# A change to a kernel

A Trainium2 kernel in Tile for eight cores. Each change is traced through the code before it is run; then its result is given, and at the end why.

## The inputs

From the reference program:

~~~python
kernel_name = 'mk_adaln_d1_jaxref_r4_3e8f2e'
~~~

The reference program's inputs, by name, type and shape, before any split over the cores:

~~~text
L0_attn_x: bfloat16 [4, 512, 512]
L0_attn_Wxproj: bfloat16 [257, 512]
L0_attn_Winproj: bfloat16 [128, 512]
L0_attn_Woutproj: bfloat16 [512, 128]
L0_attn_conv_w: bfloat16 [512, 1, 4]
L0_attn_conv_b: bfloat16 [512]
L0_attn_A_log: bfloat16 [128]
L0_attn_D: bfloat16 [512]
L0_ffn_w_router: bfloat16 [2, 512]
L0_ffn_w_fc: bfloat16 [2, 2048, 512]
L0_ffn_w_proj: bfloat16 [2, 512, 2048]
L0_c: bfloat16 [4, 512]
L0_wmod: bfloat16 [512, 3072]
~~~

## The kernel

This version passes the check below. Parts that the changes do not touch are left out, as marked.

~~~python
import numpy as np
import concourse.bass as bass
import concourse.tile as tile
from concourse import mybir
from concourse.kernels.custom_comms.mesh import tile_mesh_alltoall_device
from concourse.libnrt import PhysicalAddress, get_dma_mask_from_physical
F32 = mybir.dt.float32
BF16 = mybir.dt.bfloat16
F16 = mybir.dt.float16
I32 = mybir.dt.int32
AF = mybir.ActivationFunctionType
ALU = mybir.AluOpType
ET = mybir.EngineType
L, D, S, H = 512, 512, 128, 2048
T = 256
DT = D // 128
HT = H // 128
BLK = 32
NS = 256 + BLK
NC = 384
XB = 128 - BLK
EPS = 1e-5
HM_SCALE = 1.0 / 64
PIECES = ((0, 2, 0, 256), (0, 1, 256, 512), (1, 2, 256, 512))
def input_shard_spec():
    b = ("core_a", "core_b")
    return {"L0_attn_x": (b, None, None), "L0_wmod": (None, b + ("hbm",))}
def kernel(tc, ins, outs):
# ... lines 29 to 34 left out
    w_r, w_fc, w_pj = g("ffn_w_router"), g("ffn_w_fc"), g("ffn_w_proj")
    V, A, G, P, SP = nc.vector, nc.scalar, nc.gpsimd, nc.tensor, nc.sync
# ... lines 37 to 40 left out
    ):
        def psum(shape, dt=F32, name="ps"):
            return ps.tile(shape, dt, tag="bank", name=name)
        def st(shape, dt, name):
            return sb.tile(shape, dt, name=name)
        res = [st([128, j1 - j0, hi - lo], BF16, f"res{i}") for i, (j0, j1, lo, hi) in enumerate(PIECES)]
        every = [st([128, 8, j1 - j0, hi - lo], BF16, f"every{i}") for i, (j0, j1, lo, hi) in enumerate(PIECES)]
        with tc.manual_schedule(), nc.allow_non_contiguous_dma(reason="tiny vectors"):
# ... lines 49 to 64 left out
            ROWS = ((0, 0, 4, Wx[2 * S].rearrange("(k p) -> k p", p=128)),
# ... lines 66 to 72 left out
            def row_load(i):
                t, lo, hi, src = ROWS[i]
                SP.dma_start(out=rows[t][lo:hi, :], in_=src)
            def to_vecs(t):
                n = rows[t].shape[0]
                pt = psum([128, 12], BF16, "pvec")
                P.transpose(pt[:, 0:n], rows[t][:], idb[0:n, 0:n])
                return lambda: V.tensor_copy(vecs[t][:], pt[:, 0:n])
# ... lines 81 to 99 left out
            def wf_load(e, lo, hi):
                SP.dma_start_transpose(out=wfT[:, e, :, lo:hi], in_=w_fc[e, lo:hi, :])
            def wpc(e, ht, lo, hi):
                return wpT[lo // 256][:, e, ht, lo % 256:(hi - 1) % 256 + 1]
            def wp_load(e, lo, hi):
                SP.dma_start_transpose(out=wpT[lo // 256][:, e, :, lo % 256:(hi - 1) % 256 + 1], in_=w_pj[e, lo:hi, :])
# ... lines 106 to 130 left out
            R = st([128, DT, 4], F16, "R")
# ... lines 132 to 137 left out
            po = [psum([128, D], F32, f"po{j}") for j in range(2)]
            def warmup(n, pt=po[1]):
                for i in range(n):
                    P.matmul(pt[:], warm[:, 0:128], warm[:], start=True, stop=True, skip_group_check=True)
# ... lines 142 to 149 left out
            def taps(d, eng=V, ks=range(4)):
                for k in ks:
                    eng.tensor_scalar(dk[d][:, k, :], id16[:], cwf[:, d, k:k + 1], None, ALU.mult)
            cwf = st([128, DT, 4], F32, "cwf")
            A.copy(cwf[:], cw[:])
            def taps_a(d, ks):
                for k in ks:
                    A.activation(dk[d][:, k, :], id16[:], AF.Copy, scale=cwf[:, d, k:k + 1])
# ... lines 158 to 162 left out
            def tri_j(j):
                V.tensor_scalar(tri[:, j, :], id16[:], nst[:, j:j + 1], None, ALU.mult)
                V.tensor_add(tri[:, j, :], tri[:, j, :], trc[:])
# ... lines 166 to 177 left out
            for m in range(3):
                for k in range(DT):
                    P.matmul(pm[:, m, :], wsh[:, k, m * 128:(m + 1) * 128], sc[:, :, k], start=k == 0, stop=k == DT - 1)
            xT = st([128, DT, T], BF16, "xT")
            ptx = psum([128, DT, T], BF16, "ptx")
            for d in range(DT):
                for j in range(2):
                    P.transpose(ptx[:, d, j * 128:(j + 1) * 128], xo[:, j, d * 128:(d + 1) * 128], idb[:])
            vec0 = to_vecs(0)
            warmup(6)
# ... lines 188 to 192 left out
            wf_load(0, 640, 1152)
            n16 = st([128, 2, D], F16, "n16")
            nq = st([3, D], F16, "nq")
            mv1 = st([128, 2, 2], F32, "mv1")
            rs1 = st([128, 2], F32, "rs1")
            rsq = st([3, 1], F32, "rsq")
            V.bn_stats(st6[:, 0, :], xo[:, 0, :])
            V.bn_aggr(mv1[:, 0, :], st6[:, 0, :])
            vec0()
            V.bn_stats(st6[:, 1, :], xo[:, 1, :])
            V.bn_aggr(mv1[:, 1, :], st6[:, 1, :])
            def rstd(o, var, n=128):
                A.activation(o, var, AF.Ln, bias=eps_t[0:n, :])
                A.activation(o, o, AF.Exp, scale=-0.5)
            rstd(rsq[:], mvq[:, 1:2], 3)
            rstd(rs1[:, 0:1], mv1[:, 0, 1:2])
# ... lines 209 to 212 left out
            ca1 = st([128, 4], F32, "ca1")
            V.tensor_scalar(ca1[:], ca_, 1.0, None, ALU.add)
            V.tensor_scalar(n16[:, 1, :], xo[:, 1, :], mv1[:, 1, 0:1], rs1[:, 1:2], ALU.subtract, ALU.mult)
            taps(3, G, (0, 1))
            wdr = st([128, DT, 128], BF16, "wdr")
            G.tensor_copy(wdr[:], wd.unsqueeze(2).to_broadcast([128, DT, 128]))
            taps(3, G, (2, 3))
            ptt = [psum([128, 2, T], F16, f"tp{i}") for i in range(2)]
            for j in range(2):
                for d in range(DT):
                    P.transpose(ptt[d % 2][:, d // 2, j * 128:(j + 1) * 128], n16[:, j, d * 128:(d + 1) * 128], id16[:])
            ptq = psum([128, DT, 4], F16, "tpq")
            for d in range(DT):
                P.transpose(ptq[:, d, 0:3], nq[:, d * 128:(d + 1) * 128], id16[0:3, 0:3])
            caf = st([128, 4], F32, "caf")
            V.tensor_scalar(caf[:], ca_, 1.0, flag, ALU.add, ALU.mult)
            saf = st([128, 4], F32, "saf")
            V.tensor_scalar(saf[:], sa_, flag, None, ALU.mult)
            hTa = st([128, DT, T + 4], F16, "hT")
            for d in range(DT):
                o, i = hTa[:, d, 3:3 + T], ptt[d % 2][:, d // 2, :]
                if d % 2 == 0:
                    V.tensor_scalar(o, i, ca1[:, d:d + 1], sa_[:, d:d + 1], ALU.mult, ALU.add)
                else:
                    A.activation(o, i, AF.Identity, scale=ca1[:, d:d + 1], bias=sa_[:, d:d + 1])
            hq = st([128, DT, 3], F32, "hq")
            V.tensor_mul(hq[:], ptq[:, :, 0:3], caf[:].unsqueeze(2).to_broadcast([128, DT, 3]))
            V.tensor_add(hTa[:, :, 0:3], hq[:], saf[:].unsqueeze(2).to_broadcast([128, DT, 3]))
            wdc = st([128, DT], F32, "wdc")
            G.tensor_sub(wdc[:], wrc[:, 1, :], wrc[:, 0, :])
            sb1 = st([128, 8], F32, "sb1")
            G.tensor_copy(sb1[:, 0:4], sb_)
            G.tensor_scalar(sb1[:, 4:8], cb_, 1.0, None, ALU.add)
            wrp = st([128, DT], F32, "wrp")
            G.tensor_mul(wrp[:], sb1[:, 4:8], wdc[:])
            G.tensor_copy(R[:, :, 0], wrp[:])
            G.tensor_sub(R[:, :, 1], wrp[:], R[:, :, 0])
            junk4 = st([128, DT], F32, "junk4")
            G.tensor_mul(junk4[:], sb1[:, 0:4], wdc[:])
            gsrc = modc.rearrange("p (x y) -> p x y", y=12)[:, :, 8:12]
            g2 = st([128, 2, 4], F32, "g2")
            gab = st([128, 2, 4], F32, "gab")
            gtmp = st([128, 2, 4], F32, "gtmp")
            V.tensor_scalar(g2[:], gsrc, 2.0, None, ALU.mult)
            V.tensor_scalar(gab[:], gsrc, 0.0, 0.5, ALU.is_ge, ALU.subtract)
            V.scalar_tensor_tensor(gtmp[:], g2[:], -1.0, g2[:], ALU.mult, ALU.max)
            V.scalar_tensor_tensor(gab[:], gtmp[:], 0.5, gab[:], ALU.max, ALU.mult)
            ga, gcl = gab[:, 0, :], gab[:, 1, :]
            to_vecs(1)()
            a_neg = st([128, 1], F32, "a_neg")
            A.activation(a_neg[:], al, AF.Exp)
            taps(1)
            V.tensor_scalar(a_neg[:], a_neg[:], -1.0, None, ALU.mult)
            gas = st([128, DT], F32, "gas")
            G.tensor_scalar(gas[:], ga, 1.0 / HM_SCALE, None, ALU.mult)
            dg = st([128, DT], F32, "dg")
            G.tensor_mul(dg[:], ga, dv)
            wog = st([128, DT, S], F16, "wog")
            for d in range(DT):
                G.tensor_scalar(wog[:, d, :], wo[:, d, :], gas[:, d:d + 1], None, ALU.mult)
            RD32 = st([128, DT, 2], F32, "RD32")
            RD = st([128, DT, 4], F16, "RD")
            G.tensor_mul(RD32[:, :, 0], wrp[:], dg[:])
            G.tensor_copy(RD32[:, :, 1], dg[:])
            G.tensor_copy(RD[:, :, 0::2], RD32[:])
            G.tensor_sub(RD[:, :, 1::2], RD32[:], RD[:, :, 0::2])
            xc = [st([128, T], F16, f"xc{d}") for d in range(DT)]
            pd = psum([128, T], F32, "pd")
            for d in range(DT):
                P.matmul(pd[:], wdr[:, d, :], hTa[:, d, 3:T + 3], start=d == 0, stop=d == DT - 1)
            u = st([128, T], F32, "u")
            A.activation(u[:], pd[:], AF.Abs)
            A.activation(u[:], u[:], AF.Exp, scale=-1.0)
            A.activation(u[:], u[:], AF.Ln, bias=1.0)
            def conv(d):
                pt = psum([128, T], F32, "conv")
                for k in range(4):
                    P.matmul(pt[:], dk[d][:, k, :], hTa[:, d, k:k + T], start=k == 0, stop=k == 3)
                if d in (0, 3):
                    A.activation(xc[d][:], pt[:], AF.Identity, bias=cbf[:, d:d + 1])
                else:
                    V.tensor_scalar(xc[d][:], pt[:], cbf[:, d:d + 1], None, ALU.add)
            def proj(pt, w, i):
                for d in range(DT):
                    P.matmul(pt[:], w[:, d, :], i(d), start=d == 0, stop=d == DT - 1)
            own = lambda d: hTa[:, d, 3:T + 3]
            delta = st([128, T], F32, "delta")
            dA = st([128, T], F32, "dA")
            conv(0)
            conv(2)
            V.scalar_tensor_tensor(delta[:], pd[:], 0.0, u[:], ALU.max, ALU.add)
            conv(3)
            conv(1)
            A.activation(dA[:], delta[:], AF.Exp, scale=a_neg[:])
            dD = st([128, DT, 128], F16, "dD")
            for d in range(DT):
                A.activation(dD[:, d, :], id16[:], AF.Copy, scale=dg[:, d:d + 1])
            bup = st([128, T], F32, "bup")
            bu = st([128, T], F32, "bu")
# ... lines 312 to 315 left out
            px = psum([128, T], F32, "px")
            proj(px, winT[:], lambda d: xc[d][:])
            V.tensor_mul(bu[:], px[:], bup[:])
            V.tensor_tensor_scan(hs[:], dA[:], bu[:], 0.0, ALU.mult, ALU.add)
            hsend = st([128, 8, 1], F32, "hsend")
            hrecv = st([128, 8, 1], F32, "hrecv")
            V.tensor_scalar(hsend[:, :, 0], who[:, 0, 0:8], hs[:, T - 1:T], None, ALU.mult)
            tile_mesh_alltoall_device(tc, hrecv[:], hsend[:], replica_groups=[list(range(8))])
            wpn = st([128, H], BF16, "wpn")
            G.dma_start(out=wpn[:], in_=w_pj[0, 0:128, :])
            wf_load(0, 1152, 2048)
            wf_load(1, 0, 1024)
            wf_load(1, 1024, 2048)
            for p in ((0, 128, 256), (1, 0, 256), (0, 256, 512), (1, 256, 384), (1, 384, 512)):
                wp_load(*p)
            pC = psum([128, T], F32, "pC")
            proj(pC, wxT[:, :, S:2 * S], own)
            cum = st([128, T], F32, "cum")
            V.tensor_tensor_scan(cum[:], dA[:], zero[:], 1.0, ALU.mult, ALU.add)
            cs = st([128, T], F32, "cs")
            A.activation(cs[:], pC[:], AF.Copy, scale=HM_SCALE)
            A.copy(xT[:], ptx[:])
            hml = st([128, T], F32, "hml")
            cm = st([128, T], F32, "cm")
# ... lines 340 to 344 left out
            v0 = st([128, 4], F32, "v0")
            A.copy(v0[:], pv[:])
            v32 = st([128, 2], F32, "v32")
            V.tensor_add(v32[:], v0[:, 0::2], v0[:, 1::2])
            vv = st([128, 4], F16, "vv")
            V.tensor_copy(vv[:, 0::2], v32[:])
            V.tensor_sub(vv[:, 1::2], v32[:], vv[:, 0::2])
            sp_ = st([128, 2], F32, "sp_")
            junk5 = st([128, DT], F32, "junk5")
            A.activation(junk5[:], wrp[:], AF.Copy, accum_out=sp_[:, 0:1])
            A.activation(junk5[:], junk4[:], AF.Copy, accum_out=sp_[:, 1:2])
            for j in range(2):
                P.matmul(po[j][:], idb[:], xo[:, j, :], start=True, stop=False, skip_group_check=True)
            pw = psum([128, D], F16, "tpw")
            for d in range(DT):
                P.transpose(pw[:, d * 128:(d + 1) * 128], wog[:, d, :], id16[:])
            woT = st([128, D], F16, "woT")
            A.copy(woT[:], pw[:])
            def wf_group(d):
                pt = psum([128, 640], BF16, "tpwf")
                for n in range(5):
                    P.transpose(pt[:, n * 128:(n + 1) * 128], wfn[:, n, d * 128:(d + 1) * 128], idb[:])
                return lambda: A.copy(wfT[:, 0, d, 0:640], pt[:])
            wf0 = wf_group(0)
            wf1 = wf_group(1)
            pS = psum([128, 2], F32, "pS")
            P.matmul(pS[:], ones_f[:], sp_[:], start=True, stop=True)
            S01 = st([128, 2], F32, "S01")
            A.copy(S01[:], pS[:])
            S0n = st([128, 3], F32, "S0n")
            A.activation(S0n[:, 2:3], S01[:, 1:2], AF.Abs)
            wf0()
            G.tensor_mul(S0n[:, 0:1], S01[:, 1:2], S0n[:, 2:3])
            G.tensor_scalar(S0n[:, 1:2], S0n[:, 0:1], EPS, None, ALU.mult)
            G.tensor_scalar(S0n[:, 0:1], S0n[:, 0:1], -1.0, None, ALU.mult)
            for j in range(2):
                for d in range(DT):
                    P.matmul(po[j][:, d * 128:(d + 1) * 128], xc[d][:, j * 128:(j + 1) * 128], dD[:, d, :],
                             start=False, stop=False, skip_group_check=True)
            qm = psum([128, 2, 4], F32, "qm")
            for j in range(2):
                for d in range(DT):
                    P.matmul(qm[:, j, :], xT[:, d, j * 128:(j + 1) * 128], R[:, d, :], start=d + j == 0, stop=False,
                             skip_group_check=True)
                for d in range(DT):
                    P.matmul(qm[:, j, :], xc[d][:, j * 128:(j + 1) * 128], RD[:, d, :], start=False, stop=False,
                             skip_group_check=True)
            wf1()
            h0 = st([128, 1], F32, "h0")
            V.tensor_reduce(h0[:], hrecv[:, :, 0], mybir.AxisListType.X, ALU.add)
            hm = st([128, T], F16, "hm")
            for j in range(2):
                V.scalar_tensor_tensor(hm[:, j * 128:(j + 1) * 128], cm[:, j * 128:(j + 1) * 128], h0[:],
                                       hml[:, j * 128:(j + 1) * 128], ALU.mult, ALU.add)
            for j in range(2):
                P.matmul(qm[:, j, :], hm[:, j * 128:(j + 1) * 128], vv[:], start=False, stop=True, skip_group_check=True)
            for j in range(2):
                P.matmul(po[j][:], hm[:, j * 128:(j + 1) * 128], woT[:], start=False, stop=True, skip_group_check=True)
            def wp_group(i):
                pt = psum([128, 8, 128], BF16, "tpwp")
                for n in range(8):
                    P.transpose(pt[:, n, :], wpn[:, (i * 8 + n) * 128:(i * 8 + n + 1) * 128], idb[:])
                return lambda: A.copy(wpT[0][:, 0, i * 8:i * 8 + 8, 0:128], pt[:])
            wf2 = wf_group(2)
            wf3 = wf_group(3)
            gb_rep = st([128, DT, 128], F16, "gb_rep")
            G.tensor_copy(gb_rep[:], gcl.unsqueeze(2).to_broadcast([128, DT, 128]))
            np_ = [wp_group(i) for i in range(2)]
            gbr = st([128, D], F32, "gbr")
            prow = psum([128, 512], F32, "row_gb")
            for d in range(DT):
                P.matmul(prow[:, d * 128:(d + 1) * 128], gb_rep[:, d, :], id16[:], start=True, stop=True, skip_group_check=True)
            junk = st([128, D], F32, "junk")
            ssq = st([128, 1], F32, "ssq")
            vr = st([128, 3], F32, "vr")
            st2 = st([128, 6], F32, "st2")
            qc = st([128, 2, 4], F32, "qc")
            qs = st([128, 2, 2], F32, "qs")
            sm = st([128, 2], F32, "sm")
            mm = st([128, 1], F32, "mm")
            zc = st([128, 2], F32, "zc")
            A.activation(junk[:], po[1][:], AF.Square, accum_out=ssq[:])
            wf2()
            wf3()
            np_[0]()
            V.tensor_copy(qc[:], qm[:])
            V.tensor_add(qs[:], qc[:, :, 0::2], qc[:, :, 1::2])
            V.tensor_scalar(sm[:], qs[:, :, 1], -1.0 / D, None, ALU.mult)
            V.scalar_tensor_tensor(zc[:], sm[:], S01[:, 0:1], qs[:, :, 0], ALU.mult, ALU.add)
            V.bn_stats(st2[:], po[0][:])
            zz = st([128, 2], F32, "zz")
            V.tensor_mul(mm[:], sm[:, 1:2], sm[:, 1:2])
            V.scalar_tensor_tensor(zz[:], zc[:], -1.0, zc[:], ALU.mult, ALU.max)
            V.bn_aggr(vr[:, 0:2], st2[:])
            V.tensor_mul(zz[:], zz[:], zc[:])
            V.scalar_tensor_tensor(vr[:, 2:3], ssq[:], 1.0 / D, mm[:], ALU.mult, ALU.subtract)
            V.tensor_scalar(zz[:], zz[:], S0n[:, 1:2], None, ALU.add)
            e1 = st([128, 2], F16, "e1")
            V.scalar_tensor_tensor(e1[:], vr[:, 1:3], S0n[:, 0:1], zz[:], ALU.mult, ALU.is_lt)
            rs2 = st([128, 2], F32, "rs2")
            A.activation(rs2[:], vr[:, 1:3], AF.Ln, bias=eps_t[:])
            A.activation(rs2[:], rs2[:], AF.Exp, scale=-0.5)
            nm2 = st([128, 2], F32, "nm2")
            V.tensor_mul(nm2[:], sm[:], rs2[:])
            n2 = st([128, 2, D], BF16, "n2")
            A.activation(n2[:, 0, :], po[0][:], AF.Identity, scale=rs2[:, 0:1], bias=nm2[:, 0:1])
            np_[1]()
            pr = psum([128, 3], F32, "rank")
            P.matmul(pr[:, 0:1], tri[:, 0, :], e1[:, 0:1], start=True, stop=True, skip_group_check=True)
            P.matmul(pr[:, 1:2], mones[:], e1[:, 0:1], start=True, stop=False, skip_group_check=True)
            P.matmul(pr[:, 1:2], tri[:, 1, :], e1[:, 1:2], start=False, stop=True, skip_group_check=True)
            P.matmul(pr[:, 2:3], ones_h[:], e1[:, 0:1], start=True, stop=False, skip_group_check=True)
            P.matmul(pr[:, 2:3], ones_h[:], e1[:, 1:2], start=False, stop=True, skip_group_check=True)
            pos = pr
            perm = st([128, 2, NC], BF16, "perm")
            for j in range(2):
                V.tensor_scalar(perm[:, j, :], iota[:, j, :], pos[:, j:j + 1], None, ALU.is_equal)
            V.tensor_scalar(n2[:, 1, :], po[1][:], rs2[:, 1:2], nm2[:, 1:2], ALU.mult, ALU.add)
            eo_i = st([128, 1], I32, "eo_i")
            h2T = st([128, DT, NS], BF16, "h2T")
            permT = st([128, 3, T], BF16, "permT")
            ptp3 = psum([128, 3, T], BF16, "tpp")
            for j in range(2):
                for b, c0 in enumerate((0, 128, 256)):
                    P.transpose(ptp3[:, b, j * 128:(j + 1) * 128], perm[:, j, c0:c0 + 128], idb[:])
            ptg = [psum([128, DT, 128], F32, "gatA")] + [psum([128, 2, 160], F32, f"gatB{i}") for i in range(2)]
            PARTS = ((0, 128, lambda d: ptg[0][:, d, :]), (128, NS, lambda d: ptg[1 + d // 2][:, d % 2, :]))
            for j in range(2):
                for lo, hi, pt in PARTS:
                    for d in range(DT):
                        P.matmul(pt(d), n2[:, j, d * 128:(d + 1) * 128], perm[:, j, lo:hi],
                                 start=j == 0 and (d == 0 or lo == 128 and d == 2), stop=j == 1,
                                 skip_group_check=True)
            for lo, hi, pt in PARTS:
                for d in range(DT):
                    o, i = h2T[:, d, lo:hi], pt(d)
                    if d >= 2:
                        V.tensor_scalar(o, i, sb1[:, 4 + d:5 + d], sb1[:, d:d + 1], ALU.mult, ALU.add)
                    else:
                        A.activation(o, i, AF.Identity, scale=sb1[:, 4 + d:5 + d], bias=sb1[:, d:d + 1])
            A.copy(permT[:], ptp3[:])
            V.tensor_scalar(eo_i[:], pos[:, 2:3], 128.5, None, ALU.is_gt)
            posc = st([128, 2], F32, "posc")
            V.tensor_copy(posc[:], pos[:, 0:2])
            nd = st([128, 1], F32, "nd")
            V.tensor_scalar(nd[:], pos[:, 2:3], 128.0, None, ALU.subtract)
            V.tensor_mul(nd[:], nd[:], nd[:])
            ext_i = st([128, 1], I32, "ext_i")
            V.tensor_scalar(ext_i[:], nd[:], BLK * BLK + 0.5, None, ALU.is_gt)
            A.copy(gbr[:], prow[:])
            z = st([128, 2], F32, "z")
            V.tensor_mul(z[:], zc[:], rs2[:])
            x1 = st([128, 2, D], F32, "x1")
            A.copy(x1[:, 0, :], po[0][:])
            V.tensor_copy(x1[:, 1, :], po[1][:])
            pw_ = st([128, 2], F32, "pw_")
            A.activation(pw_[:], z[:], AF.Abs, bias=S01[:, 1:2])
            A.activation(pw_[:], pw_[:], AF.Exp, scale=-1.0)
            V.tensor_scalar_add(pw_[:], pw_[:], 1.0)
            V.reciprocal(pw_[:], pw_[:])
            COL = ((0, 128), (128, 128), (256, BLK))
            aT = [st([128, HT, w], BF16, f"aT{b}") for b, (_, w) in enumerate(COL)]
            def fc(pt, e, h, w, hts):
                for i, ht in enumerate(hts):
                    for d in range(DT):
                        P.matmul(pt[:, i * w:(i + 1) * w], wfT[:, e, d, ht * 128:(ht + 1) * 128], h(d),
                                 start=d == 0, stop=d == DT - 1)
            pend = []
            def act_end():
                if pend:
                    V.tensor_mul(*pend.pop())
            def act(pt, out):
                n = pt.shape[0]
                hb = wk.tile([128, 512], BF16, name="hb")[0:n, :]
                mx = wk.tile([128, 512], BF16, name="mx")[0:n, :]
                A.copy(hb, pt)
                V.tensor_scalar(mx, hb, 0.25, None, ALU.mult)
                act_end()
                V.tensor_max(mx, mx, hb)
                pend.append((out, mx, hb))
            def chosen(fn):
                with tc.If(eo > 0) as cmp:
                    fn(1)
                with cmp.Else():
                    fn(0)
            def flat(a):
                return a.rearrange("p h t -> p (h t)")
            hcol = lambda b: (lambda d: h2T[:, d, COL[b][0]:COL[b][0] + COL[b][1]])
            for e in range(2):
                for h4 in range(HT // 4):
# ... lines 535 to 538 left out
            pts = psum([128, 512], F32, "fc")
            chosen(lambda e: fc(pts, e, hcol(2), BLK, range(HT)))
            act(pts[:], flat(aT[2][:]))
            act_end()
            CS = ((0, 256), (256, 384), (384, 512))
            ys = [[st([128, hi - lo], BF16, f"ys{c}{e}") for e in range(2)] for c, (lo, hi) in enumerate(CS)]
            yo = st([128, D], BF16, "yo")
            def proj_e(c, e, mid=None):
                lo, hi = CS[c]
                pt = psum([128, hi - lo], F32, "pj")
                for ht in range(HT):
                    if mid and ht == HT // 2:
                        mid()
                    P.matmul(pt[:], aT[e][:, ht, :], wpc(e, ht, lo, hi), start=ht == 0, stop=ht == HT - 1)
                V.tensor_mul(ys[c][e][:], pt[:], gbr[:, lo:hi])
            def part_o(pt, e, lo, hi):
                for ht in range(HT):
                    q = ht % 4 * BLK
                    P.matmul(pt[q:q + BLK, :], aT[2][:, ht, :], wpc(e, ht, lo, hi), start=ht < 4, stop=ht >= HT - 4,
                             tile_position=(0, q), skip_group_check=True)
            def proj_o(lo, hi):
                pt = psum([128, 256], F32, "pj")
                chosen(lambda e: part_o(pt, e, lo, hi))
                V.tensor_mul(yo[:, lo:hi], pt[:], gbr[:, lo:hi])
            def fin(pts, c, blks, first, last):
                lo, hi = CS[c]
                for j in range(2):
                    for blk in blks:
                        y = yo[:, lo:hi] if blk == 2 else ys[c][blk][:]
                        P.matmul(pts[j][:], permT[:, blk, j * 128:(j + 1) * 128], y, start=blk == first, stop=blk == last)
            def fin_out(pts, c):
                lo, hi = CS[c]
                for j in range(2):
                    r = res[0][:, j, :] if c == 0 else res[1 + j][:, 0, lo - 256:hi - 256]
                    V.scalar_tensor_tensor(r, pts[j][:], pw_[:, j:j + 1], x1[:, j, lo:hi], ALU.mult, ALU.add)
            proj_e(0, 0)
            proj_e(0, 1)
            proj_o(0, 256)
            proj_e(1, 0)
            pb = st([128, 2], F32, "pb")
            aX = st([128, HT, XB], BF16, "aX")
            pTX = st([XB, T], BF16, "pTX")
            yX = st([XB, D], BF16, "yX")
            def of_e(a):
                return a.rearrange("p o n -> p (o n)")
            def corr_x(lo, hi, pt):
                py = pt[0:XB, 0:hi - lo]
                for ht in range(HT):
                    P.matmul(py, aX[:, ht, :], of_e(wpT[lo // 256][:, bass.ds(eo, 1), ht, :]), start=ht == 0,
                             stop=ht == HT - 1)
                V.tensor_mul(yX[:, lo:hi], py, gbr[0:XB, lo:hi])
            def add_x(lo, hi, pts):
                for j in range(2):
                    pt = pts[j][:, 0:hi - lo]
                    P.matmul(pt, pTX[:, j * 128:(j + 1) * 128], yX[:, lo:hi], start=True, stop=True)
                    V.scalar_tensor_tensor(x1[:, j, lo:hi], pt, pb[:, j:j + 1], x1[:, j, lo:hi], ALU.mult, ALU.add)
            ext = nc.values_load(ext_i[0:1, 0:1], engines=[ET.PE, ET.Activation, ET.DVE], min_val=0, max_val=1)
            with tc.If(ext > 0):
                xs = st([128, 2], F32, "xs")
                xa = st([128, 2], F32, "xa")
                xe = st([128, 2], F32, "xe")
                bad = st([128, 2], F32, "bad")
                V.tensor_add(xa[:], posc[:], tok[:])
                V.tensor_scalar(xs[:], xa[:], -2.0, NS - 1.0, ALU.mult, ALU.add)
                V.tensor_copy(xe[:], e1[:])
                V.tensor_mul(xs[:], xs[:], xe[:])
                V.tensor_add(xs[:], xs[:], xa[:])
                V.tensor_scalar(xs[:], xs[:], 128.0 + BLK, None, ALU.subtract)
                V.tensor_scalar(bad[:], xs[:], 0.0, None, ALU.is_ge)
                V.tensor_scalar(xs[:], xs[:], tok[:, 0:1], None, ALU.subtract)
                permX = st([128, 2, XB], BF16, "permX")
                for j in range(2):
                    V.tensor_scalar(permX[:, j, :], iota[:, 0, 0:XB], xs[:, j:j + 1], None, ALU.is_equal)
                hX = st([128, DT, XB], BF16, "hX")
                ptg_x = psum([128, 512], F32, "gatX")
                for d in range(DT):
                    pt = ptg_x[:, d * XB:(d + 1) * XB]
                    for j in range(2):
                        P.matmul(pt, n2[:, j, d * 128:(d + 1) * 128], permX[:, j, :], start=j == 0, stop=j == 1)
                    V.tensor_scalar(hX[:, d, :], pt, sb1[:, 4 + d:5 + d], sb1[:, d:d + 1], ALU.mult, ALU.add)
                aXt = st([XB, H], BF16, "aXt")
                ptf_x = [psum([128, 512], F32, "fcX") for _ in range(2)]
                ptp = psum([128, 1024], BF16, "tpX")
                for i in range(4):
                    pt = ptf_x[i % 2][0:XB, :]
                    for d in range(DT):
                        P.matmul(pt, hX[:, d, :], of_e(wfT[:, bass.ds(eo, 1), d, i * 512:(i + 1) * 512]), start=d == 0,
# ... lines 626 to 628 left out
                for i in range(2):
                    for ht in range(8):
                        P.transpose(ptp[:, ht * XB:(ht + 1) * XB], aXt[:, (i * 8 + ht) * 128:(i * 8 + ht + 1) * 128],
                                    idb[0:XB, 0:XB])
                    V.tensor_copy(flat(aX[:, i * 8:(i + 1) * 8, :]), ptp[:, 0:8 * XB])
                for j in range(2):
                    P.transpose(ptp[0:XB, j * 128:(j + 1) * 128], permX[:, j, :], idb[:])
                V.tensor_copy(pTX[:], ptp[0:XB, 0:T])
                corr_x(0, 256, ptf_x[0])
                V.tensor_mul(pb[:], pw_[:], bad[:])
                add_x(0, 256, (ptf_x[1], ptg_x))
                V.tensor_sub(pw_[:], pw_[:], pb[:])
            f0 = [psum([128, 256], F32, "fin") for j in range(2)]
            fin(f0, 0, (0, 1, 2), 0, 2)
# ... lines 643 to 652 left out
            def fin1():
                fin(f1, 1, (0, 1, 2), 0, 2)
                fin(f2, 2, (0, 2), 0, 1)
                fin_out(f1, 1)
# ... lines 657 to 660 left out
        with tc.collective(replica_groups=[list(range(8))], shared_outs=[e[:] for e in every], sems=len(PIECES)) as cc:
            recv = list(cc.sems)
            for arm in tc.SwitchCoreId([ET.Pool, ET.SP], n=128):
                rank = arm.logical % 8
                if rank == 0:
# ... lines 666 to 668 left out
                    cc.wait_entry_barrier(synchronizes=[e[:] for e in every])
                    for i, (j0, j1, lo, hi) in enumerate(PIECES):
                        nc.gpsimd.dma_start(out=outv[:, 0, j0:j1, lo:hi], in_=res[i][:])
                        cc.wait_inc(recv[i], tot, acquire=[every[i][:]])
                        nc.sync.dma_start(out=outv[:, 1:8, j0:j1, lo:hi], in_=every[i][:, 1:8])
                else:
                    pa = _core(arm, 0)
                    for i in range(len(PIECES)):
                        cc.remote_dma(every[i][:, rank], res[i][:], remote_sem=recv[i], pid=pa.pnc, routing_id=pa.rid,
                                      dma_engine_mask=_mask(arm, rank, 0))
def _core(arm, r):
    from concourse.libnrt import logical_to_physical_core_id
    lg = arm.logical - arm.logical % 8 + r
    return PhysicalAddress.from_phys(logical_to_physical_core_id(lg), node_id=arm.pa.node_id)
def _mask(arm, src, dst):
    return get_dma_mask_from_physical(_core(arm, src).phys, _core(arm, dst).phys)
~~~

## The check

Each version is built for the chip and then run in the instruction-level simulator with its race detector on. The run must end, and the outputs must be finite and agree with the reference within bounds. A version can fail by a data race, a semaphore race, a deadlock, NaN or inf, wrong values, a read of memory that it has not written, or a refusal by the build. The simulator fills memory that was never written with NaN and refuses most reads of bytes that still belong to an earlier tile. Tile gives a tile its slot at its first write; tiles of one tag take their slots in the order in which the code first writes them, while other ready work may be reordered; a deadlock over slots is found when the kernel is built.

## Change 1, to the kernel above

~~~diff
--- before.py
+++ after.py
@@ -243,12 +243,9 @@
             sb1 = st([128, 8], F32, "sb1")
             G.tensor_copy(sb1[:, 0:4], sb_)
             G.tensor_scalar(sb1[:, 4:8], cb_, 1.0, None, ALU.add)
-            wrp = st([128, DT], F32, "wrp")
-            G.tensor_mul(wrp[:], sb1[:, 4:8], wdc[:])
-            G.tensor_copy(R[:, :, 0], wrp[:])
-            G.tensor_sub(R[:, :, 1], wrp[:], R[:, :, 0])
-            junk4 = st([128, DT], F32, "junk4")
-            G.tensor_mul(junk4[:], sb1[:, 0:4], wdc[:])
+            wrj = st([128, 2, DT], F32, "wrj")
+            G.tensor_mul(wrj[:, 0, :], sb1[:, 4:8], wdc[:])
+            G.tensor_mul(wrj[:, 1, :], sb1[:, 0:4], wdc[:])
             gsrc = modc.rearrange("p (x y) -> p x y", y=12)[:, :, 8:12]
             g2 = st([128, 2, 4], F32, "g2")
             gab = st([128, 2, 4], F32, "gab")
@@ -258,6 +255,8 @@
             V.scalar_tensor_tensor(gtmp[:], g2[:], -1.0, g2[:], ALU.mult, ALU.max)
             V.scalar_tensor_tensor(gab[:], gtmp[:], 0.5, gab[:], ALU.max, ALU.mult)
             ga, gcl = gab[:, 0, :], gab[:, 1, :]
+            sp_ = st([128, 2], F32, "sp_")
+            V.tensor_reduce(sp_[:], wrj[:], mybir.AxisListType.X, ALU.add)
             to_vecs(1)()
             a_neg = st([128, 1], F32, "a_neg")
             A.activation(a_neg[:], al, AF.Exp)
@@ -270,16 +269,30 @@
             wog = st([128, DT, S], F16, "wog")
             for d in range(DT):
                 G.tensor_scalar(wog[:, d, :], wo[:, d, :], gas[:, d:d + 1], None, ALU.mult)
+            xc = [st([128, T], F16, f"xc{d}") for d in range(DT)]
+            pd = psum([128, T], F32, "pd")
+            for d in range(DT):
+                P.matmul(pd[:], wdr[:, d, :], hTa[:, d, 3:T + 3], start=d == 0, stop=d == DT - 1)
+            pS = psum([128, 2], F32, "pS")
+            P.matmul(pS[:], ones_f[:], sp_[:], start=True, stop=True)
+            S01 = st([128, 2], F32, "S01")
+            V.tensor_copy(S01[:], pS[:])
+            S0m = st([128, 1], F32, "S0m")
+            V.tensor_scalar(S0m[:], S01[:, 0:1], -1.0 / D, None, ALU.mult)
+            S0n = st([128, 3], F32, "S0n")
+            V.scalar_tensor_tensor(S0n[:, 2:3], S01[:, 1:2], -1.0, S01[:, 1:2], ALU.mult, ALU.max)
+            V.scalar_tensor_tensor(S0n[:, 0:1], S01[:, 1:2], -1.0, S0n[:, 2:3], ALU.mult, ALU.mult)
+            V.tensor_scalar(S0n[:, 1:2], S0n[:, 0:1], -EPS, None, ALU.mult)
+            wrp = st([128, DT], F32, "wrp")
+            G.tensor_scalar(wrp[:], wrj[:, 0, :], S0m[:], None, ALU.add)
+            G.tensor_copy(R[:, :, 0], wrp[:])
+            G.tensor_sub(R[:, :, 1], wrp[:], R[:, :, 0])
             RD32 = st([128, DT, 2], F32, "RD32")
             RD = st([128, DT, 4], F16, "RD")
             G.tensor_mul(RD32[:, :, 0], wrp[:], dg[:])
             G.tensor_copy(RD32[:, :, 1], dg[:])
             G.tensor_copy(RD[:, :, 0::2], RD32[:])
             G.tensor_sub(RD[:, :, 1::2], RD32[:], RD[:, :, 0::2])
-            xc = [st([128, T], F16, f"xc{d}") for d in range(DT)]
-            pd = psum([128, T], F32, "pd")
-            for d in range(DT):
-                P.matmul(pd[:], wdr[:, d, :], hTa[:, d, 3:T + 3], start=d == 0, stop=d == DT - 1)
             u = st([128, T], F32, "u")
             A.activation(u[:], pd[:], AF.Abs)
             A.activation(u[:], u[:], AF.Exp, scale=-1.0)
@@ -321,12 +334,10 @@
             hrecv = st([128, 8, 1], F32, "hrecv")
             V.tensor_scalar(hsend[:, :, 0], who[:, 0, 0:8], hs[:, T - 1:T], None, ALU.mult)
             tile_mesh_alltoall_device(tc, hrecv[:], hsend[:], replica_groups=[list(range(8))])
-            wpn = st([128, H], BF16, "wpn")
-            G.dma_start(out=wpn[:], in_=w_pj[0, 0:128, :])
             wf_load(0, 1152, 2048)
             wf_load(1, 0, 1024)
             wf_load(1, 1024, 2048)
-            for p in ((0, 128, 256), (1, 0, 256), (0, 256, 512), (1, 256, 384), (1, 384, 512)):
+            for p in ((0, 0, 256), (1, 0, 256), (0, 256, 512), (1, 256, 384), (1, 384, 512)):
                 wp_load(*p)
             pC = psum([128, T], F32, "pC")
             proj(pC, wxT[:, :, S:2 * S], own)
@@ -349,10 +360,6 @@
             vv = st([128, 4], F16, "vv")
             V.tensor_copy(vv[:, 0::2], v32[:])
             V.tensor_sub(vv[:, 1::2], v32[:], vv[:, 0::2])
-            sp_ = st([128, 2], F32, "sp_")
-            junk5 = st([128, DT], F32, "junk5")
-            A.activation(junk5[:], wrp[:], AF.Copy, accum_out=sp_[:, 0:1])
-            A.activation(junk5[:], junk4[:], AF.Copy, accum_out=sp_[:, 1:2])
             for j in range(2):
                 P.matmul(po[j][:], idb[:], xo[:, j, :], start=True, stop=False, skip_group_check=True)
             pw = psum([128, D], F16, "tpw")
@@ -367,29 +374,23 @@
                 return lambda: A.copy(wfT[:, 0, d, 0:640], pt[:])
             wf0 = wf_group(0)
             wf1 = wf_group(1)
-            pS = psum([128, 2], F32, "pS")
-            P.matmul(pS[:], ones_f[:], sp_[:], start=True, stop=True)
-            S01 = st([128, 2], F32, "S01")
-            A.copy(S01[:], pS[:])
-            S0n = st([128, 3], F32, "S0n")
-            A.activation(S0n[:, 2:3], S01[:, 1:2], AF.Abs)
             wf0()
-            G.tensor_mul(S0n[:, 0:1], S01[:, 1:2], S0n[:, 2:3])
-            G.tensor_scalar(S0n[:, 1:2], S0n[:, 0:1], EPS, None, ALU.mult)
-            G.tensor_scalar(S0n[:, 0:1], S0n[:, 0:1], -1.0, None, ALU.mult)
             for j in range(2):
                 for d in range(DT):
                     P.matmul(po[j][:, d * 128:(d + 1) * 128], xc[d][:, j * 128:(j + 1) * 128], dD[:, d, :],
                              start=False, stop=False, skip_group_check=True)
-            qm = psum([128, 2, 4], F32, "qm")
+            qm = psum([128, 2, 2], F32, "qm")
+            def q_add(j, lhsT, rhs, start=False, stop=False):
+                for k in range(2):
+                    P.matmul(qm[:, j, :], lhsT, rhs[:, k::2], start=start and k == 0, stop=stop and k == 1, skip_group_check=True)
             for j in range(2):
                 for d in range(DT):
-                    P.matmul(qm[:, j, :], xT[:, d, j * 128:(j + 1) * 128], R[:, d, :], start=d + j == 0, stop=False,
-                             skip_group_check=True)
+                    q_add(j, xT[:, d, j * 128:(j + 1) * 128], R[:, d, :], start=d + j == 0)
                 for d in range(DT):
-                    P.matmul(qm[:, j, :], xc[d][:, j * 128:(j + 1) * 128], RD[:, d, :], start=False, stop=False,
-                             skip_group_check=True)
+                    q_add(j, xc[d][:, j * 128:(j + 1) * 128], RD[:, d, :])
             wf1()
+            wf2 = wf_group(2)
+            wf2()
             h0 = st([128, 1], F32, "h0")
             V.tensor_reduce(h0[:], hrecv[:, :, 0], mybir.AxisListType.X, ALU.add)
             hm = st([128, T], F16, "hm")
@@ -397,19 +398,12 @@
                 V.scalar_tensor_tensor(hm[:, j * 128:(j + 1) * 128], cm[:, j * 128:(j + 1) * 128], h0[:],
                                        hml[:, j * 128:(j + 1) * 128], ALU.mult, ALU.add)
             for j in range(2):
-                P.matmul(qm[:, j, :], hm[:, j * 128:(j + 1) * 128], vv[:], start=False, stop=True, skip_group_check=True)
+                q_add(j, hm[:, j * 128:(j + 1) * 128], vv, stop=True)
             for j in range(2):
                 P.matmul(po[j][:], hm[:, j * 128:(j + 1) * 128], woT[:], start=False, stop=True, skip_group_check=True)
-            def wp_group(i):
-                pt = psum([128, 8, 128], BF16, "tpwp")
-                for n in range(8):
-                    P.transpose(pt[:, n, :], wpn[:, (i * 8 + n) * 128:(i * 8 + n + 1) * 128], idb[:])
-                return lambda: A.copy(wpT[0][:, 0, i * 8:i * 8 + 8, 0:128], pt[:])
-            wf2 = wf_group(2)
             wf3 = wf_group(3)
             gb_rep = st([128, DT, 128], F16, "gb_rep")
             G.tensor_copy(gb_rep[:], gcl.unsqueeze(2).to_broadcast([128, DT, 128]))
-            np_ = [wp_group(i) for i in range(2)]
             gbr = st([128, D], F32, "gbr")
             prow = psum([128, 512], F32, "row_gb")
             for d in range(DT):
@@ -418,37 +412,33 @@
             ssq = st([128, 1], F32, "ssq")
             vr = st([128, 3], F32, "vr")
             st2 = st([128, 6], F32, "st2")
-            qc = st([128, 2, 4], F32, "qc")
-            qs = st([128, 2, 2], F32, "qs")
             sm = st([128, 2], F32, "sm")
             mm = st([128, 1], F32, "mm")
-            zc = st([128, 2], F32, "zc")
+            za = st([128, 2], F32, "za")
+            zz = st([128, 2], F32, "zz")
+            n2 = st([128, 2, D], BF16, "n2")
+            zc = qm[:, :, 0]
+            V.tensor_scalar(sm[:], qm[:, :, 1], -1.0 / D, None, ALU.mult)
+            V.scalar_tensor_tensor(za[:], zc, -1.0, zc, ALU.mult, ALU.max)
+            V.bn_stats(st2[:], po[0][:])
             A.activation(junk[:], po[1][:], AF.Square, accum_out=ssq[:])
-            wf2()
-            wf3()
-            np_[0]()
-            V.tensor_copy(qc[:], qm[:])
-            V.tensor_add(qs[:], qc[:, :, 0::2], qc[:, :, 1::2])
-            V.tensor_scalar(sm[:], qs[:, :, 1], -1.0 / D, None, ALU.mult)
-            V.scalar_tensor_tensor(zc[:], sm[:], S01[:, 0:1], qs[:, :, 0], ALU.mult, ALU.add)
-            V.bn_stats(st2[:], po[0][:])
-            zz = st([128, 2], F32, "zz")
+            A.activation(n2[:, 0, :], po[0][:], AF.Identity, bias=sm[:, 0:1])
             V.tensor_mul(mm[:], sm[:, 1:2], sm[:, 1:2])
-            V.scalar_tensor_tensor(zz[:], zc[:], -1.0, zc[:], ALU.mult, ALU.max)
+            V.tensor_mul(zz[:], za[:], zc)
             V.bn_aggr(vr[:, 0:2], st2[:])
-            V.tensor_mul(zz[:], zz[:], zc[:])
+            V.tensor_scalar(zz[:], zz[:], S0n[:, 1:2], None, ALU.add)
             V.scalar_tensor_tensor(vr[:, 2:3], ssq[:], 1.0 / D, mm[:], ALU.mult, ALU.subtract)
-            V.tensor_scalar(zz[:], zz[:], S0n[:, 1:2], None, ALU.add)
             e1 = st([128, 2], F16, "e1")
             V.scalar_tensor_tensor(e1[:], vr[:, 1:3], S0n[:, 0:1], zz[:], ALU.mult, ALU.is_lt)
+            lnv = st([128, 2], F32, "lnv")
+            rsb = st([128, 2], BF16, "rsb")
+            rsf = st([128, 2], F32, "rsf")
             rs2 = st([128, 2], F32, "rs2")
-            A.activation(rs2[:], vr[:, 1:3], AF.Ln, bias=eps_t[:])
-            A.activation(rs2[:], rs2[:], AF.Exp, scale=-0.5)
-            nm2 = st([128, 2], F32, "nm2")
-            V.tensor_mul(nm2[:], sm[:], rs2[:])
-            n2 = st([128, 2, D], BF16, "n2")
-            A.activation(n2[:, 0, :], po[0][:], AF.Identity, scale=rs2[:, 0:1], bias=nm2[:, 0:1])
-            np_[1]()
+            A.activation(lnv[:], vr[:, 1:3], AF.Ln, bias=eps_t[:])
+            A.activation(rsb[:], lnv[:], AF.Exp, scale=-0.5)
+            A.activation(rs2[:], lnv[:], AF.Exp, scale=-0.5)
+            V.tensor_scalar(n2[:, 1, :], po[1][:], sm[:, 1:2], None, ALU.add)
+            V.tensor_copy(rsf[:], rsb[:])
             pr = psum([128, 3], F32, "rank")
             P.matmul(pr[:, 0:1], tri[:, 0, :], e1[:, 0:1], start=True, stop=True, skip_group_check=True)
             P.matmul(pr[:, 1:2], mones[:], e1[:, 0:1], start=True, stop=False, skip_group_check=True)
@@ -456,32 +446,31 @@
             P.matmul(pr[:, 2:3], ones_h[:], e1[:, 0:1], start=True, stop=False, skip_group_check=True)
             P.matmul(pr[:, 2:3], ones_h[:], e1[:, 1:2], start=False, stop=True, skip_group_check=True)
             pos = pr
+            wf3()
+            A.copy(gbr[:], prow[:])
             perm = st([128, 2, NC], BF16, "perm")
             for j in range(2):
-                V.tensor_scalar(perm[:, j, :], iota[:, j, :], pos[:, j:j + 1], None, ALU.is_equal)
-            V.tensor_scalar(n2[:, 1, :], po[1][:], rs2[:, 1:2], nm2[:, 1:2], ALU.mult, ALU.add)
+                V.tensor_scalar(perm[:, j, :], iota[:, j, :], pos[:, j:j + 1], rsf[:, j:j + 1], ALU.is_equal, ALU.mult)
             eo_i = st([128, 1], I32, "eo_i")
             h2T = st([128, DT, NS], BF16, "h2T")
             permT = st([128, 3, T], BF16, "permT")
-            ptp3 = psum([128, 3, T], BF16, "tpp")
-            for j in range(2):
-                for b, c0 in enumerate((0, 128, 256)):
-                    P.transpose(ptp3[:, b, j * 128:(j + 1) * 128], perm[:, j, c0:c0 + 128], idb[:])
-            ptg = [psum([128, DT, 128], F32, "gatA")] + [psum([128, 2, 160], F32, f"gatB{i}") for i in range(2)]
-            PARTS = ((0, 128, lambda d: ptg[0][:, d, :]), (128, NS, lambda d: ptg[1 + d // 2][:, d % 2, :]))
-            for j in range(2):
-                for lo, hi, pt in PARTS:
+            ptg = [[psum([128, 2, w], F32, f"gat{w}{i}") for i in range(2)] for w in (128, 160)]
+            for j in range(2):
+                for b, (lo, hi) in enumerate(((0, 128), (128, NS))):
                     for d in range(DT):
-                        P.matmul(pt(d), n2[:, j, d * 128:(d + 1) * 128], perm[:, j, lo:hi],
-                                 start=j == 0 and (d == 0 or lo == 128 and d == 2), stop=j == 1,
-                                 skip_group_check=True)
-            for lo, hi, pt in PARTS:
+                        P.matmul(ptg[b][d // 2][:, d % 2, :], n2[:, j, d * 128:(d + 1) * 128], perm[:, j, lo:hi],
+                                 start=j == 0 and d % 2 == 0, stop=j == 1, skip_group_check=True)
+            for b, (lo, hi) in enumerate(((0, 128), (128, NS))):
                 for d in range(DT):
-                    o, i = h2T[:, d, lo:hi], pt(d)
+                    o, i = h2T[:, d, lo:hi], ptg[b][d // 2][:, d % 2, :]
                     if d >= 2:
                         V.tensor_scalar(o, i, sb1[:, 4 + d:5 + d], sb1[:, d:d + 1], ALU.mult, ALU.add)
                     else:
                         A.activation(o, i, AF.Identity, scale=sb1[:, 4 + d:5 + d], bias=sb1[:, d:d + 1])
+            ptp3 = psum([128, 3, T], BF16, "tpp")
+            for j in range(2):
+                for b, c0 in enumerate((0, 128, 256)):
+                    P.transpose(ptp3[:, b, j * 128:(j + 1) * 128], perm[:, j, c0:c0 + 128], idb[:])
             A.copy(permT[:], ptp3[:])
             V.tensor_scalar(eo_i[:], pos[:, 2:3], 128.5, None, ALU.is_gt)
             posc = st([128, 2], F32, "posc")
@@ -491,9 +480,8 @@
             V.tensor_mul(nd[:], nd[:], nd[:])
             ext_i = st([128, 1], I32, "ext_i")
             V.tensor_scalar(ext_i[:], nd[:], BLK * BLK + 0.5, None, ALU.is_gt)
-            A.copy(gbr[:], prow[:])
             z = st([128, 2], F32, "z")
-            V.tensor_mul(z[:], zc[:], rs2[:])
+            V.tensor_mul(z[:], zc, rs2[:])
             x1 = st([128, 2, D], F32, "x1")
             A.copy(x1[:, 0, :], po[0][:])
             V.tensor_copy(x1[:, 1, :], po[1][:])
@@ -501,6 +489,7 @@
             A.activation(pw_[:], z[:], AF.Abs, bias=S01[:, 1:2])
             A.activation(pw_[:], pw_[:], AF.Exp, scale=-1.0)
             V.tensor_scalar_add(pw_[:], pw_[:], 1.0)
+            V.tensor_mul(pw_[:], pw_[:], rsf[:])
             V.reciprocal(pw_[:], pw_[:])
             COL = ((0, 128), (128, 128), (256, BLK))
             aT = [st([128, HT, w], BF16, f"aT{b}") for b, (_, w) in enumerate(COL)]
@@ -608,7 +597,7 @@
                 V.tensor_scalar(xs[:], xs[:], tok[:, 0:1], None, ALU.subtract)
                 permX = st([128, 2, XB], BF16, "permX")
                 for j in range(2):
-                    V.tensor_scalar(permX[:, j, :], iota[:, 0, 0:XB], xs[:, j:j + 1], None, ALU.is_equal)
+                    V.tensor_scalar(permX[:, j, :], iota[:, 0, 0:XB], xs[:, j:j + 1], rsf[:, j:j + 1], ALU.is_equal, ALU.mult)
                 hX = st([128, DT, XB], BF16, "hX")
                 ptg_x = psum([128, 512], F32, "gatX")
                 for d in range(DT):
~~~

### Trace

1. The hunks in order.
 - wrp, R and junk4 give way to `wrj` [128,2,4], filled by G.
 - `sp_` becomes one V reduce.
 - The xc/pd block moves up. pS, S01, S0m, S0n and a centred `wrp` follow it, ahead of RD.
 - wpn goes, and the first wp_load is (0,0,256).
 - The old sp_ and S0n code goes.
 - `qm` shrinks to [128,2,2], fed by `q_add`.
 - wf2 moves up and wp_group goes.
 - qc, qs and nm2 go, and `zc` becomes `qm[:, :, 0]`.
 - n2 loses its scale; rsb and rsf are new.
 - perm and permX take a factor rsf.
 - The gather uses four tiles of tag "bank", and ptp3 follows them.
 - gbr is copied earlier, and pw_ takes rsf.

2. wrj and sp_. Both halves of `wrj` are written by G before `V.tensor_reduce(sp_[:], wrj[:], ...X...)`, which maps [128,2,4] to [128,2], all fp32. `sp_[:,0]` is the sum over d of the old wrp and `sp_[:,1]` that of the old junk4. Old and new meanings agree.

3. Does the move of pS make a cycle? PE runs the pd matmuls (hTa, wdr), then `P.matmul(pS[:], ones_f[:], sp_[:]...)`. V wrote sp_ before `to_vecs(1)()`, and hTa comes earlier still on V and A. G's `wrp` waits for S0m on V, which waits for pS. Nothing that PE needs for pS comes after wrp on G, since wdr was made before. No cycle shows. Where ones_f is written is left out.

4. S0n signs. The old column 0 is -(S1·|S1|) and column 1 is EPS·S1·|S1|. The new `V.scalar_tensor_tensor(S0n[:, 0:1], S01[:, 1:2], -1.0, S0n[:, 2:3], ALU.mult, ALU.mult)` gives -S1·|S1|, and multiplying it by -EPS gives the old column 1. The operands are in SBUF.

5. Centring. The old zc is q0 - (Σx/D)·S0. The new wrp is w - S0/D, so q0 becomes q0 - S0·Σx/D. R and RD take that wrp; the lines that make pv are left out, but vv comes from it as before.

6. q_add. For k=0 the rhs is columns 0 and 2, for k=1 columns 1 and 3. Each pair lands on qm[:,j,0:2], so column 0 holds hi+lo of q and column 1 the two parts of the sum, as qs did. `start` is true only at j=0, d=0, k=0. The Trainium skill's PSUM page says first_mm clears the bank's bits over the written quadrants. Thus j=1, d=0, k=0 overwrites and k=1 adds; a middle trip (j=0, d=2) adds; the last is hm with j=1, k=1, stop. `vv` is passed as a tile, and `rhs[:, k::2]` indexes it as elsewhere.

7. Removed wpn. Rows 0..127 of expert 0 were loaded by G and transposed on PE. Now wp_load(0,0,256) writes wpT[0][:,0,:,0:256], since (255)%256+1 = 256. All columns are covered. It is issued from SP with the other transposes, so no second transposing stream appears.

8. New readers of qm. `zc = qm[:, :, 0]` is a view of PSUM. `V.tensor_scalar(sm[:], qm[:, :, 1], ...)` has one PSUM input. `V.tensor_mul(zz[:], za[:], zc)` and `V.tensor_mul(z[:], zc, rs2[:])` have one each. Then `V.scalar_tensor_tensor(za[:], zc, -1.0, zc, ALU.mult, ALU.max)` has in0 and in1 both equal to zc, hence two tensor inputs from PSUM in one VectorE instruction. Before the change, zc was an SBUF tile, `zc = st([128, 2], F32, "zc")`.

9. Is that legal? The skill's PSUM page allows a VectorE instruction at most one tensor input from PSUM; given two, the chip reads the second as zeros with no error. Neither input is a pointer scalar, and this op is not in the excepted pairs. The operand is not allowed. Executed as on the chip, za = max(-zc, 0): for zc = 0.5 it is 0 rather than 0.5, zz loses its square term, and e1 sends such tokens by the wrong comparison. So the line is either refused in the build or gives wrong routing. No later line rewrites za.

10. Scale folding. perm is 0 or rsf, and rsf is a copy of the bf16 rsb, so it is exact in bf16 perm. The gather gives (x-mean)·rsf. permT carries rsf again, and `V.tensor_mul(pw_[:], pw_[:], rsf[:])` before the reciprocal cancels it. permX and pTX do the same, with pb = pw_·bad. The algebra holds.

11. PSUM slots. The pool's bufs are left out; eight banks exist. At the gather po0, po1, qm and pr are held, and four gat tiles make eight. wf3 and prow are freed by `wf3()` and `A.copy(gbr[:], prow[:])`, neither of which depends on the gather. ptp3 is the ninth, but gat tiles are freed by the h2T writes, which are ahead of `A.copy(permT...)` on A. Those writes need only gather matmuls already issued on PE. No deadlock.

12. Gather starts. `start=j == 0 and d % 2 == 0` fires once per tile; d=1 and d=3 find clear bits and overwrite; j=1 adds. A reads tile 0 and V tile 1 of each pair, in different banks. The largest tile is 2·160·4 = 1280 bytes, within a bank.

13. Order on A and V. n2[:,0] on A needs sm from V; V's vr[:,2:3] needs ssq from A, issued before n2. rs2 needs vr. No wait turns back.

14. Weighing. The rest traces as sound. The one certain fault is the za line with two PSUM tensor inputs, which meets the build before any value exists. The forecast is a refusal for an illegal operand; should the build let it through, wrong values from routing come next, and a pass remains possible only if neither build nor simulator holds to the rule.

Verdict before the run: the build refuses it (chance of passing: 30 in 100).

### Result

The version was refused by the build.

~~~text
AssertionError: scalar_tensor_tensor: in0 and in1 cannot both be in PSUM; an instruction reads at most one non-scalar input from PSUM (copy one to SBUF first)
~~~

## Trying a fix

Steps 8 and 9 found it: `zc = qm[:, :, 0]` makes the two zc operands of the `za` instruction in0 and in1 in PSUM, as the message says. A negation into SBUF followed by a maximum leaves one PSUM input per instruction.

~~~diff
--- before.py
+++ after.py
@@ -420,5 +420,6 @@
             zc = qm[:, :, 0]
             V.tensor_scalar(sm[:], qm[:, :, 1], -1.0 / D, None, ALU.mult)
-            V.scalar_tensor_tensor(za[:], zc, -1.0, zc, ALU.mult, ALU.max)
+            V.tensor_scalar(za[:], zc, -1.0, None, ALU.mult)
+            V.tensor_max(za[:], za[:], zc)
             V.bn_stats(st2[:], po[0][:])
             A.activation(junk[:], po[1][:], AF.Square, accum_out=ssq[:])
~~~

The first new line has one PSUM input, and the second reads `za` from SBUF and `zc` from PSUM, so za is |zc| and the refused form is gone. No tile and no bank is added. The other printed two-tensor instructions of the change have at most one PSUM input. What remains is what the refusal may have hidden: slots of tag "bank" in left-out lines, and the bounds under bf16 scale folding. A pass is likely. Chance of passing: 80 in 100.

The patched version passed the check.

The patched version passed, so the build accepts the two instructions and the outputs stay within bounds; it was not run on a chip. The patch removes the second PSUM tensor input, which is the fault itself, and adds no order beyond what `za` needs. It adds one VectorE instruction and keeps the rest of the change. Another place to mend is `zc` itself: a copy of `qm[:, :, 0]` in SBUF would serve all its readers.

## Why change 1 failed

The deciding rule is in the Trainium skill's PSUM page: a VectorE instruction may take at most one tensor input from PSUM. The builder enforces it for this operation. Before the change, `zc = st([128, 2], F32, "zc")` lay in SBUF, fed by way of `V.tensor_copy(qc[:], qm[:])`, so the same form on `zz` was allowed.

On a chip. The build refuses this version, so no program exists and nothing reaches a chip.

The trace in hindsight. Step 8 found the pair of operands and step 9 closed it with the limit of one PSUM tensor input. The result settles the doubt in step 14: the builder itself enforces the rule. Step 3 rested on the unseen writer of `ones_f`, step 5 on the unseen lines for `pv`, and step 11 on the unseen buffer count. The refusal tests none of these, but the patched version keeps the lines that those steps traced, and it passed.

To carry over. When a change drops an SBUF copy and turns its name into a view of a PSUM tile, check every VectorE instruction, the PSUM page's excepted pairs apart, that uses the name as a tensor input: its other tensor input must not be in PSUM either, whether it is the same name or another tile. A pointer scalar does not count.
